# A change to a kernel

A Trainium2 kernel in raw Bass. Each change is traced through the code before it is run; then its result is given, and at the end why.

## The inputs

From the reference program:

~~~python
kernel_name = 'mk_conv_seq_d2_conv_nhwc256_r4_bc0e19'
~~~

The reference program's inputs, by name, type and shape:

~~~text
x: float32 [16, 56, 56, 64]
L0_conv_gamma: float32 [64]
L0_conv_beta: float32 [64]
L1_conv_n1_g: float32 [64]
L1_conv_n1_b: float32 [64]
L1_conv_n2_g: float32 [64]
L1_conv_n2_b: float32 [64]
L1_conv_w1: float32 [2, 8, 8, 8]
L1_conv_b1: float32 [2, 8, 8]
L1_conv_w2: float32 [2, 8, 8, 8]
L1_conv_b2: float32 [2, 8, 8]
L1_conv_mw1: float32 [64, 256]
L1_conv_mb1: float32 [256]
L1_conv_mw2: float32 [256, 64]
L1_conv_mb2: float32 [64]
~~~

## The kernel

This version passes the check below. Parts that the changes do not touch are left out, as marked.

~~~python
from contextlib import ExitStack
import numpy as np
import concourse.bass as bass
from concourse import mybir
F32 = mybir.dt.float32
F32R = mybir.dt.float32r
I32 = mybir.dt.int32
ALU = mybir.AluOpType
ACT = mybir.ActivationFunctionType
AX_X = mybir.AxisListType.X
B, H, W, C = 16, 56, 56, 64
N_TOK = B * H * W
NB = 8
BS = C // NB
HID = 4 * C
# ... lines 16 to 21 stand in the diff
KR = 2 * KF
KHP = (KF + 1) // 2
SPEC = KF * KF
# ... lines 25 to 27 left out
SLICES = 7
SW = W // SLICES
S1, S2, L1, L2, INVW, FIN, B_CHUNKS = 0, 8, 16, 24, 32, 40, 48
A_CHUNKS = 14
BANK_X, BANK_M, BANK_HID = 0, 3, 4
# ... lines 33 to 47 left out
def x_bank(i, k):
    if i == 0:
        return 5 + k % 2
    return BANK_M if i == 1 and k % 2 == 1 else BANK_X
def before_in_bank(banks):
    last = {b: k for k, b in enumerate(banks)}
# ... lines 54 to 56 left out
        last[b] = k
    return out
B_BANK = [(1, 2, 4, 5, 6, 7)[k % 6] if k < L2 else 1 + k % 2 for k in range(B_CHUNKS)]
FIRST_WHITEN = (0, 1, 2, 3, 4, 5, 6)
Y0_DVE = 40
WIDE = 4
ORDER = (4, 0, 1, 2, 3, 5, 6, 7)
WHITEN = (BANK_X,) * 5 + (1, 2)
# ... lines 65 to 82 left out
class MlpChunks:
    def __init__(self, i):
        self.order = mlp_order(i)
        self.at = {what: k for k, what in enumerate(self.order)}
        self.bank = [mlp_bank(i, what) for what in self.order]
        self.before = before_in_bank(self.bank)
        self.act_done = {what: n + 1 for n, what in enumerate(what for what in self.order if what[0] != "out")}
CH_MLP = [MlpChunks(i) for i in range(PAIRS)]
C_CHUNKS = len(CH_MLP[0].order)
# ... lines 92 to 98 stand in the diff
def offsets(cols):
    at, out = 0, {}
    for name, n in cols.items():
        out[name] = (at, at + n)
        at += n
    return out, at
def build(nc, x, consts, params, out):
    c_at, c_n = offsets(CONST_COLS)
    p_at, p_n = offsets(PARAM_COLS)
    x_v = x.rearrange("(t b) h w c -> t (b h) (w c)", b=2)
    out_v = out.rearrange("(t b) h w c -> t (b h) (w c)", b=2)
    with ExitStack() as ctx:
        def sb(name, shape, dtype=F32):
            return ctx.enter_context(nc.sbuf_tensor(name, shape, dtype))
# ... lines 113 to 116 left out
        def cc(name, rows=128):
            return cst[0:rows, c_at[name][0]:c_at[name][1]]
        def pp(name, rows=128):
            return prm[0:rows, p_at[name][0]:p_at[name][1]]
        ident = cc("ident")
# ... lines 122 to 125 left out
        hbias = sb("hbias", [128, 2])
        b1_dc = sb("b1_dc", [128, 2])
# ... lines 128 to 150 stand in the diff
        s_cent, s_gram = sem("s_cent"), sem("s_gram")
        s_first, s_cent_part = [sem(f"s_first{q}") for q in range(4)], sem("s_cent_part")
        s_last = [sem(f"s_last{q}") for q in range(4)]
# ... lines 154 to 164 left out
        mwm_ps = psum[:, BANK_M, 128:128 + HID]
        pilot = sb("pilot", [128, C])
# ... lines 167 to 173 stand in the diff
        pivot_inv = sb("pivot_inv", [C, 2])
        mult = sb("mult", [C, 2])
# ... lines 176 to 187 left out
        xbuf = [xin, ybuf, fbuf, n2]
        cent = [hbuf, rbuf]
        x_in, pe_a, pe_b, pe_c = sem("x_in"), sem("pe_a"), sem("pe_b"), sem("pe_c")
        a_act, whitened = sem("a_act"), sem("whitened")
        b_act, b_dve = sem("b_act"), sem("b_dve")
        c_act, c_dve = sem("c_act"), sem("c_dve")
        ln_step = [sem("ln1_step"), sem("ln2_step")]
        norm1_step = sem("norm1_step")
        r_begun, h0_scaled, p_first, h_scaled = sem("r_begun"), sem("h0_scaled"), sem("p_first"), sem("h_scaled")
        shrunk, y_ready = sem("shrunk"), sem("y_ready")
        h_ready, r_ready = sem("h_ready"), sem("r_ready")
# ... lines 199 to 205 stand in the diff
        y_v = p_y[:].rearrange("p (c m) -> p c m", m=128)
# ... lines 207 to 224 stand in the diff
            t = bank[B_BANK[L1 + k]][:, 0:(z - a) * KF]
            return [(o_v[C * b:C * b + C, half, s, a:z, :], t[C * s:C * s + C, :].rearrange("p (k w) -> p k w", w=KF),
                     pp("fb1")[C * s:C * s + C, half:half + 1]) for s in range(2)]
        with nc.Block() as block:
            @block.sync
            def _(sp):
                def load_for_covariance():
                    for q in range(4):
                        sp.dma_start(xin[:, quarter(q, 2 * C)], x_v[0][:, quarter(q, 2 * C)]).then_inc(s_first[q], 16)
                    sp.dma_start(beta_row[:], params[0:1, p_at["beta"][0]:p_at["beta"][1]]).then_inc(s_beta, 16)
# ... lines 235 to 247 stand in the diff
                def load(p):
                    src = x_v[ORDER[p]]
                    sp.dma_start(xin[:], src).then_inc(x_in, 16)
# ... lines 251 to 257 stand in the diff
                sp.wait_ge(pe_a, A_CHUNKS + 7)
                load(2)
                for i in range(1, PAIRS - 2):
                    sp.wait_ge(pe_a, (i + 1) * A_CHUNKS + 7)
                    load(i + 2)
                    for s in range(SLICES):
                        store(i - 1, s)
# ... lines 265 to 300 stand in the diff
                def residual(i):
                    pool.wait_ge(h_ready, i)
                    for k in range(2):
                        ws = slice(k * WP, (k + 1) * WP)
                        if i > 1:
                            pool.wait_ge(c_dve, (i - 2) * C_DVE + out_done(3 + 3 * k))
                        nc.gpsimd.tensor_tensor(r4[i % 2][:, ws], h_tok[:, ws], y4[:, ws], ALU.add).then_inc(r_ready, 1)
# ... lines 308 to 326 left out
            def _(dve):
# ... lines 328 to 333 left out
                def covariance_and_factor():
                    count = [0]
                    def link(ins, wait=True):
                        ins.then_inc(s_dve, 1)
# ... lines 338 to 343 stand in the diff
                    dve.wait_ge(s_ones, 3)
# ... lines 345 to 352 stand in the diff
                        dve.wait_ge(s_x[t % 4], 16 * (t // 4) + (0 if t % 4 == 0 else 16))
                        if t >= 2:
                            dve.wait_ge(s_gram, t - 1)
                        centred(t, slice(0, WP * CW), slice(0, FREE)).then_inc(s_cent, 1)
                    for q in range(4):
                        if q > 0:
                            dve.wait_ge(s_first[q], 16)
                        centred(0, quarter(q, CW), quarter(q, 2 * C)).then_inc(s_cent_part if q < 3 else s_cent, 1)
# ... lines 361 to 363 left out
                    link(nc.vector.tensor_copy(elim[:, 0, C:2 * C], ident[0:C, 0:C]), wait=False)
# ... lines 365 to 441 left out
                def mean_rstd(i, ln, half=None):
                    count = [1]
                    ws = slice(0, W) if half is None else slice(WP * half, WP * half + WP)
# ... lines 445 to 452 left out
                    mean, dev, var, rstd, t = (small[:, 5 * ln + j, ws] for j in range(5))
# ... lines 454 to 470 left out
                def multiply_rstd(i, k):
                    nc.vector.tensor_tensor(half_w(n2, k), half_w(rf[i % 2], k), bc(small[:, 8, k * WP:(k + 1) * WP], WP),
                                            ALU.mult).then_inc(n2_ready, 1)
                def ln1_stats(i, parts):
                    dve.wait_ge(whitened, (i + 1) * 7)
# ... lines 476 to 479 left out
                def ln1_subtract(i, k):
                    ws = slice(k * WP, (k + 1) * WP)
# ... lines 482 to 493 stand in the diff
                    if i < PAIRS - 2:
# ... lines 495 to 497 left out
                def ev_whiten(i, ks):
# ... lines 499 to 502 left out
                    for k in ks:
# ... lines 504 to 510 stand in the diff
                        dve.wait_ge(pe_b, i * B_CHUNKS + L1 + k + 1)
                        for dst, src, bias in layer_1_parts(k):
                            last = nc.vector.tensor_scalar(dst, src, bias, 0.0, ALU.add, ALU.max)
                        last.then_inc(b_dve, 1)
                def ev_layer_2(i, cs):
                    for c in cs:
                        half, k = c // 4, c % 4
                        dve.wait_ge(pe_b, i * B_CHUNKS + L2 + c + 1)
# ... lines 519 to 521 left out
                        nc.vector.tensor_tensor(
# ... lines 523 to 525 left out
                            ALU.add).then_inc(b_dve, 1)
# ... lines 527 to 529 left out
                def ev_mlp(i, s):
                    k = CH_MLP[i].at["out", s]
# ... lines 532 to 541 stand in the diff
                    for k in ks:
                        if k == 0:
                            dve.wait_ge(r_ready, 2 * i + 1)
# ... lines 545 to 551 stand in the diff
                    last = stat_w(rf[i % 2], range(7 * k, 7 * k + 7))
# ... lines 553 to 606 left out
                def first_h():
                    for k in range(7):
                        dve.wait_ge(whitened, k + 1)
                        last = stat_w(ybuf, range(8 * k, 8 * k + 8))
                    last.then_inc(ln_step[0], 1)
                    mean_rstd(0, 0)
                    late, early = slice(Y0_DVE, W), slice(0, Y0_DVE)
# ... lines 614 to 620 stand in the diff
                    masked_weights()
# ... lines 622 to 629 left out
            def _(pe):
                def covariance():
                    pe.wait_ge(s_ones, 1)
                    pe.wait_ge(s_first[0], 16)
                    nc.tensor.matmul(pil, pilot_w[:], xin[:, 0:C], start=True, stop=True).then_inc(s_pilot, 1)
                    def gram_tile(t):
                        for w in range(WP):
                            if t in (0, PAIRS - 1) and w % 7 == 0 and w < 21:
# ... lines 638 to 644 stand in the diff
                                continue
                            for v in range(2):
                                cols = slice(v * (C + 1), (v + 1) * (C + 1))
                                last = nc.tensor.matmul(gram[C * v:C * v + C, cols], pair[:, 1 + C * v:1 + C * v + C], pair[:, cols],
                                                        start=False, stop=False, skip_group_check=True)
                        last.then_inc(s_gram, 1)
                    for t in range(PAIRS):
                        gram_tile(t)
                        if t == 0:
                            pe.wait_ge(s_beta, 16)
                            pe.wait_ge(s_ones, MEMSETS)
# ... lines 656 to 660 left out
                    pe.wait_ge(a_act, 7)
                    pe.wait_ge(s_dve, DV_GRAM - 1)
                    nc.tensor.matmul(row_ps, gtmp[:, C:C + 1], ident[0:C, 0:C], start=True, stop=True).then_inc(s_pe, 1)
                    pe.wait_ge(s_dve, DV_ROW)
                    nc.tensor.matmul(outer_ps, rowd[:, 0:C], rowd[:, 0:C], start=True, stop=True).then_inc(s_pe, 1)
                def mean_column():
# ... lines 667 to 673 stand in the diff
                    pe.wait_ge(s_mw1, 1)
                    pe.wait_ge(a_act, 2 * 7)
                    for m in range(2):
                        last = nc.tensor.matmul(hb_ps[:, m:m + 1], pp("mw1", C)[:, HH * m:HH * m + HH], pp("b2", C),
# ... lines 678 to 680 left out
                def factor():
                    for k in range(C - 1):
                        j = max(k - 1, 0)
                        rows = elim[:, j % 2, k:k + C + 1]
                        pe.wait_ge(s_dve, DV_COV + 4 * j)
                        one = nc.tensor.matmul(rowk_ps[k % 2], ident[0:C, k:k + 1].broadcast_to((C, C)), rows,
                                               start=True, stop=(k == 0))
                        if k > 0:
                            pe.wait_ge(s_dve, DV_COV + 4 * j + 2)
                            one = nc.tensor.matmul(rowk_ps[k % 2], ahead_v[:, j % 2:j % 2 + 1].broadcast_to((C, C)),
                                                   rows, start=False, stop=True)
# ... lines 692 to 700 left out
                def free_b(i, k):
                    j, earlier = B_BEFORE[k]
                    if earlier:
                        if B_BANK[k] >= BANK_HID and i > 1:
                            pe.wait_ge(c_act, (i - 2) * C_ACT + CH_MLP[i - 2].act_done["hid", SLICES - 1, 1, 1])
                        if i == 0:
                            return bank[B_BANK[k]]
                        i = i - 1
                    if "act" in B_READERS[j]:
                        pe.wait_ge(b_act, i * B_ACT + b_done("act", j))
                    if "dve" in B_READERS[j]:
                        pe.wait_ge(b_dve, i * B_DVE + b_done("dve", j))
                    return bank[B_BANK[k]]
# ... lines 714 to 731 left out
                def transpose_x(i, ks):
                    if 0 in ks:
                        pe.wait_ge(*((x_in, 16 * i) if i > 0 else (s_x[0], 16)))
                    for k in ks:
# ... lines 736 to 744 left out
                        elif i > 1:
                            pe.wait_ge(whitened, (i - 1) * 7 + 5)
# ... lines 747 to 752 left out
                def whiten(i, ks):
                    pe.wait_ge(*((a_act, i * 7 + 7) if i > 0 else (x0_ready, 1)))
                    for k in ks:
                        if i > 0 and 0 < k < 5:
                            pe.wait_ge(whitened, i * 7 + k)
# ... lines 758 to 764 stand in the diff
                    if i == 0:
# ... lines 766 to 789 stand in the diff
                    for k in range(0, 8, 2):
                        part, half = k // 4, k // 2 % 2
                        pe.wait_ge(b_act, i * B_ACT + b_done("act", S2 + 3 if part == 0 else L1 - 1))
                        a, z = L1_PARTS[part]
                        t = [free_b(i, L1 + k + b) for b in range(2)]
                        for s in range(2):
                            for b in range(2):
                                one = nc.tensor.matmul(t[b][:, 0:(z - a) * KF],
# ... lines 798 to 802 left out
                def layer_2(i, c):
# ... lines 804 to 807 left out
                    for j in range(L2_KH[k]):
                        at = (half * KF + 8 * k + j) * KR
# ... lines 810 to 814 left out
                def inv_w(i, ks):
                    for k in ks:
# ... lines 817 to 819 left out
                            last = nc.tensor.matmul(t[:, j * 112:j * 112 + 112], y_v[:, 4 * k + j, :], cc("invw"),
                                                    start=True, stop=True)
                        last.then_inc(pe_b, 1)
                def inv_h(i, k):
                    q, h = k // 2, k % 2
                    pe.wait_ge(b_act, i * B_ACT + b_done("act", INVW + 4 * h + 3))
                    t = [free_b(i, FIN + 2 * k + d) for d in range(2)]
                    for m in range(2):
# ... lines 828 to 834 stand in the diff
                def transpose_n(i, s):
# ... lines 836 to 838 left out
                        pe.wait_ge(n2_ready, 2 * i + 2)
# ... lines 840 to 847 stand in the diff
                    for m, v in ((0, 0), (0, 1), (1, 0), (1, 1)):
                        t = free_c(i, ("hid", s, m, v))
                        nc.tensor.matmul(t[:, 0:4 * ROWS], mw1s[C * v:C * v + C, HH * m:HH * m + HH],
                                         n2T[C * v:C * v + C, s % 2, :], start=True, stop=True).then_inc(pe_c, 1)
                def mlp_out(i, s):
                    t = free_c(i, ("mlp", s))
                    pe.wait_ge(c_act, i * C_ACT + CH_MLP[i].act_done["hid", s, 1, 1])
                    for m in range(2):
                        for v in range(2):
                            last = nc.tensor.matmul(t[C * v:C * v + C, 0:4 * ROWS], pp("mw2")[:, C * m:C * m + C],
                                                    hid[:, s % 2, m, v, :], start=(m == 0), stop=(m == 1))
                    last.then_inc(pe_c, 1)
                def turn_out(i, s):
# ... lines 861 to 868 stand in the diff
                    if s > 0:
# ... lines 870 to 954 left out
                pe.wait_ge(s_ones, MEMSETS)
# ... lines 956 to 962 left out
                last_mlp(PAIRS - 1)
            @block.scalar
            def _(act):
# ... lines 966 to 1003 stand in the diff
                            act.wait_ge(pe_b, i * B_CHUNKS + L1 + k + 1)
                            for dst, src, bias in layer_1_parts(k):
                                last = nc.scalar.activation(dst, src, ACT.Relu, bias=bias)
                            last.then_inc(b_act, 1)
                def ev_inv_w(i, ks):
                    for k in ks:
                        act.wait_ge(pe_b, i * B_CHUNKS + INVW + k + 1)
                        nc.scalar.copy(g_v[:, :, k // 4, :, 4 * (k % 4):4 * (k % 4) + 4],
                                       bank[B_BANK[INVW + k]][:, 0:448].rearrange("p (j w m) -> p m w j", j=4, m=2)).then_inc(b_act, 1)
                def ev_n2(i, s):
                    k = CH_MLP[i].at["n2", s]
# ... lines 1015 to 1021 stand in the diff
                        act.wait_ge(pe_c, i * C_CHUNKS + k + 1)
                        nc.scalar.activation(hid[:, s % 2, m, v, :], bank[CH_MLP[i].bank[k]][:, 0:4 * ROWS], ACT.Gelu,
                                             bias=hbias[:, m:m + 1]).then_inc(c_act, 1)
                def ev_mlp_t(i, s):
                    k = CH_MLP[i].at["mlp", s]
# ... lines 1027 to 1033 stand in the diff
                    ev_n2(i, 0)
                    ev_n2(i, 1)
# ... lines 1036 to 1054 left out
                def step(i, ahead2, behind):
# ... lines 1056 to 1074 left out
                    slice_(2, lambda j: x_next(2, j))
                    slice_(3, first_inv_w)
# ... lines 1077 to 1085 stand in the diff
                act.wait_ge(a_act, 7)
                nc.scalar.activation(xT[:], xT[:], ACT.Identity, bias=negm[:]).then_inc(x0_ready, 1)
                act.wait_ge(s_prm, 16)
                nc.scalar.activation(mw1s[:], pp("mw1"), ACT.Identity, scale=pp("g2")).then_inc(s_mw1, 1)
                nc.scalar.activation(b1_dc[:], pp("b1c"), ACT.Identity, scale=float(W)).then_inc(s_b1, 1)
                act.wait_ge(s_ones, MEMSETS)
# ... lines 1092 to 1098 stand in the diff
                for w in range(Y0_DVE, W):
                    last = nc.scalar.activation(h_tok[:, w], ybuf[:, w * C:(w + 1) * C].rearrange("p (j h) -> p j h", h=2),
                                                ACT.Identity, bias=small[:, 4, w:w + 1], scale=small[:, 3, w:w + 1])
# ... lines 1102 to 1111 left out
MEMSETS = 8
L1_PARTS = [(0, 15), (15, KF)]
L2_OUT = [CH // 2 * (q % 2) + q // 2 for q in range(CH)]
def constants():
    at, n = offsets(CONST_COLS)
    c = np.zeros((128, n), np.float32)
    def put(name, m):
        c[:m.shape[0], at[name][0]:at[name][1]] = m.reshape(m.shape[0], -1)
# ... lines 1120 to 1135 stand in the diff
        rows = slice(KF * s, KF * s + KF)
        inv[0, rows, :, 0] = (wk * cos).T
        inv[0, rows, :, 1] = sign * (wk * sin).T
# ... lines 1139 to 1149 stand in the diff
    for cs, r in ((0, 0), (0, 1), (1, 0), (1, 1)):
        for s, sign in enumerate((1.0, -1.0)):
# ... lines 1152 to 1166 left out
def layout(i):
    at, n = offsets(PARAM_COLS)
    p = np.zeros((128, n), np.float32)
    def put(name, m):
        p[:m.shape[0], at[name][0]:at[name][1]] = m.reshape(m.shape[0], -1)
    def rows(v):
# ... lines 1173 to 1191 left out
    put("mw1", np.tile(mix(i["L1_conv_mw1"]), (2, 1)))
# ... lines 1193 to 1196 left out
    put("mb2", np.tile(i["L1_conv_mb2"], 2).reshape(128, 1))
# ... lines 1198 to 1200 left out
    g1c = np.zeros((2, 2, CH, 2), np.float32)
# ... lines 1202 to 1225 left out
~~~

## The check

Each version is built for the chip and then run in the instruction-level simulator with its race detector on. The run must end, and the outputs must be finite and agree with the reference within bounds. A version can fail by a data race, a semaphore race, a deadlock, NaN or inf, wrong values, a read of memory that it has not written, or a refusal by the build. The simulator fills memory that was never written with NaN and refuses most reads of bytes that still belong to an earlier tile.

## Change 1, to the kernel above

~~~diff
--- before.py
+++ after.py
@@ -16,6 +16,7 @@
 KF = H // 2 + 1
 PAIRS = B // 2
 ROWS = 2 * H
+RP = 128
 FREE = W * C
 WP = W // 2
 CH = C // 2
@@ -92,7 +93,7 @@
 C_ACT, C_DVE = len(CH_MLP[0].act_done), SLICES
 def out_done(s):
     return s + 1
-CONST_COLS = {"ident": 128, "below": C, "minus": C, "f1": 2 * KR, "f2": 4 * KF, "invw": 112, "invh": 2 * ROWS,
+CONST_COLS = {"ident": 128, "below": C, "minus": C, "f1": KR, "f2": KR, "invw": 112, "invh": 2 * RP,
               "mask1": 256, "mask2": 128}
 PARAM_COLS = {"w1": 512, "w2": 256, "mw1": HID, "mw2": 2 * C, "beta": C, "g1": C, "b1": C, "mb2": 1,
               "fb2": 128, "gamma": 1, "g2": 1, "b2": 1, "fb1": 2, "mb1": 2, "g1c": 2, "b1c": 2}
@@ -128,23 +129,23 @@
         negm = sb("negm", [128, 1])
         CW = 130
         xin = sb("xin", [ROWS, FREE])
-        ybuf = sb("ybuf", [ROWS, FREE])
-        hbuf = sb("hbuf", [ROWS, WP * CW])
-        rbuf = sb("rbuf", [ROWS, WP * CW])
-        fbuf = sb("fbuf", [ROWS, FREE])
-        n2 = sb("n2", [ROWS, FREE])
-        xT = sb("xT", [128, WP * ROWS])
+        ybuf = sb("ybuf", [RP, FREE])
+        hbuf = sb("hbuf", [RP, WP * CW])
+        rbuf = sb("rbuf", [RP, WP * CW])
+        fbuf = sb("fbuf", [RP, FREE])
+        n2 = sb("n2", [RP, FREE])
+        xT = sb("xT", [128, WP * RP])
         u_r = sb("u_r", [128, CH * 2 * KR])
         p_y = sb("p_y", [128, CH * 128])
         o_g = sb("o_g", [128, 2 * KF * KR + C - KR])
         n2T = sb("n2T", [128, 2, 4 * ROWS])
         hid = sb("hid", [HH, 2, 2, 2, 4 * ROWS])
-        mlp_t = sb("mlp_t", [128, 4 * ROWS])
-        oslice = sb("oslice", [ROWS, 2, SW * C])
+        mlp_t = sb("mlp_t", [128, 4 * RP])
+        oslice = sb("oslice", [RP, 2, SW * C])
         layer2 = sb("layer2", [128, L2_BUFS, 512])
         clamped = sb("clamped", [128, L2_BUFS, 512])
-        stats = sb("stats", [ROWS, W, 6])
-        small = sb("small", [ROWS, 10, W])
+        stats = sb("stats", [RP, W, 6])
+        small = sb("small", [RP, 10, W])
         psum = ctx.enter_context(nc.psum_tensor("psum", [128, 8, 512], F32))
         s_ident, s_cst, s_prm, s_x = sem("s_ident"), sem("s_cst"), sem("s_prm"), [sem(f"s_x{j}") for j in range(4)]
         s_ones, s_pilot, s_pilot_sb = sem("s_ones"), sem("s_pilot"), sem("s_pilot_sb")
@@ -167,7 +168,7 @@
         pilot_w = sb("pilot_w", [ROWS, 128])
         gtmp = sb("gtmp", [C, C + 1])
         eps_i = sb("eps_i", [C, C])
-        one_row = sb("one_row", [1, ROWS])
+        one_row = sb("one_row", [1, RP])
         beta_row = sb("beta_row", [1, C])
         elim = sb("elim", [C, 2, 2 * C])
         ahead_v = sb("ahead_v", [C, 2])
@@ -199,7 +200,9 @@
         n2_ready = sem("n2_ready")
         stored = [sem("stored0"), sem("stored1")]
         bank = [psum[:, j, :] for j in range(8)]
-        u_v = u_r[0:ROWS, :].rearrange("p (m j) -> p m j", j=CH)
+        u_v = u_r[0:C + H, :].rearrange("p (k b s j) -> p k b s j", b=2, s=2, j=CH)
+        xT_v = xT[:].rearrange("p (w b r) -> p w b r", b=2, r=C)[:, :, :, 0:H]
+        mlp_t_v = mlp_t[:].rearrange("p (w b r) -> p w b r", b=2, r=C)[:, :, :, 0:H]
         g_v = u_r[:, 0:FREE].rearrange("p (m h w j) -> p m h w j", m=2, h=2, w=W)
         p_v = p_y[:, 0:2 * 2 * SPEC].rearrange("p (s h k w) -> p s h k w", s=2, h=2, k=KF)
         o_v = o_g[:, 0:2 * 2 * SPEC].rearrange("p (h k s w) -> p h s k w", h=2, s=2, k=KF)
@@ -207,18 +210,18 @@
         y_w = p_y[:].rearrange("p (h j m) -> p h j m", h=2, j=CH)[:, :, :, 0:KR].rearrange("p h j (b k) -> p h k b j", b=2)
         h_nat = hbuf[:, 0:FREE]
         rf = [rbuf[:, 0:FREE], fbuf[:]]
-        h_w = h_nat.rearrange("p (j m) -> p j m", j=CH)
-        h_tok = h_nat.rearrange("p (j w h) -> p w j h", j=CH, h=2)
+        h_w = h_nat.rearrange("p (j h w) -> p j h w", j=CH, h=2)
+        h_tok = h_nat.rearrange("p (j h w) -> p w j h", j=CH, h=2)
         def quarter(q, cols):
             return slice(q * WP // 4 * cols, (q + 1) * WP // 4 * cols)
         def bc(ap2, n):
-            return ap2.unsqueeze(2).broadcast_to((ROWS, n, C))
+            return ap2.unsqueeze(2).broadcast_to((RP, n, C))
         def row(name, n):
-            return pp(name, ROWS).unsqueeze(1).broadcast_to((ROWS, n, C))
+            return pp(name, RP).unsqueeze(1).broadcast_to((RP, n, C))
         def half_h(k):
-            return h_nat.rearrange("p (j w h) -> p j w h", j=CH, h=2)[:, :, k * WP:(k + 1) * WP, :]
+            return h_w[:, :, :, k * WP:(k + 1) * WP]
         def row_h(name):
-            return pp(name, ROWS).rearrange("p (j h) -> p j h", h=2).unsqueeze(2).broadcast_to((ROWS, CH, WP, 2))
+            return pp(name, RP).unsqueeze(2).broadcast_to((RP, C, W))
         def layer_1_parts(k):
             part, half, b = k // 4, k // 2 % 2, k % 2
             a, z = L1_PARTS[part]
@@ -235,13 +238,13 @@
                     for t in range(1, PAIRS - 1):
                         if t >= 4:
                             sp.wait_ge(s_cent, t - 3)
-                        sp.dma_start(xbuf[t % 4][:], x_v[t]).then_inc(s_x[t % 4], 16)
+                        sp.dma_start(xbuf[t % 4][0:ROWS, :], x_v[t]).then_inc(s_x[t % 4], 16)
                         if t == 3:
                             sp.dma_start(cst[:, 0:c_at["f1"][0]], consts[:, 0:c_at["f1"][0]]).then_inc(s_ident, 16)
                     sp.wait_ge(s_cent, PAIRS - 4)
                     for q in range(4):
                         cols = quarter(q, 2 * C)
-                        sp.dma_start(xbuf[3][:, cols], x_v[PAIRS - 1][:, cols]).then_inc(s_last[q], 16)
+                        sp.dma_start(xbuf[3][0:ROWS, cols], x_v[PAIRS - 1][:, cols]).then_inc(s_last[q], 16)
                     sp.wait_ge(s_gram, PAIRS)
                     sp.dma_start(prm[:], params).then_inc(s_prm, 16)
                     sp.dma_start(cst[:, c_at["f1"][0]:c_n], consts[:, c_at["f1"][0]:c_n]).then_inc(s_cst, 16)
@@ -251,7 +254,9 @@
                 def store(p, s):
                     sp.wait_ge(c_dve, p * C_DVE + out_done(s))
                     o = out_v[ORDER[p]]
-                    sp.dma_start(o[:, s * SW * C:(s + 1) * SW * C], oslice[:, s % 2, :]).then_inc(stored[s % 2], 16)
+                    for b in range(2):
+                        sp.dma_start(o[H * b:H * b + H, s * SW * C:(s + 1) * SW * C],
+                                     oslice[C * b:C * b + H, s % 2, :]).then_inc(stored[s % 2], 16)
                 load_for_covariance()
                 sp.wait_ge(pe_a, 7)
                 load(1)
@@ -265,36 +270,35 @@
                 for p in range(PAIRS - 3, PAIRS):
                     for s in range(SLICES):
                         store(p, s)
-                sp.wait_ge(stored[0], 16 * 4 * PAIRS)
-                sp.wait_ge(stored[1], 16 * 3 * PAIRS)
+                sp.wait_ge(stored[0], 32 * 4 * PAIRS)
+                sp.wait_ge(stored[1], 32 * 3 * PAIRS)
             @block.gpsimd
             def _(pool):
                 nc.gpsimd.memset(pilot_w[:], 1.0 / ROWS).then_inc(s_ones, 1)
                 for t in cent:
-                    nc.gpsimd.memset(t[:].rearrange("p (w k) -> p w k", k=CW)[:, :, 0:CW:CW - 1], 1.0).then_inc(s_ones, 1)
+                    nc.gpsimd.memset(t[0:ROWS, :].rearrange("p (w k) -> p w k", k=CW)[:, :, 0:CW:CW - 1], 1.0).then_inc(s_ones, 1)
                 nc.gpsimd.memset(one_row[:], 1.0).then_inc(s_ones, 1)
                 nc.gpsimd.memset(wy[:], 0.0).then_inc(s_ones, 1)
                 nc.gpsimd.memset(o_g[:], 0.0).then_inc(s_ones, 1)
                 nc.gpsimd.memset(p_y[:], 0.0).then_inc(s_ones, 1)
                 nc.gpsimd.memset(u_r[:], 0.0).then_inc(s_ones, 1)
+                nc.gpsimd.memset(mlp_t[:], 0.0).then_inc(s_ones, 1)
+                nc.gpsimd.memset(xT[:], 0.0).then_inc(s_ones, 1)
                 y4 = ybuf[:].rearrange("p (w j h) -> p w j h", j=CH, h=2)
                 r4 = [t.rearrange("p (w j h) -> p w j h", j=CH, h=2) for t in rf]
                 def scale_and_bias(i):
-                    h4 = h_nat.rearrange("p (j w h) -> p j w h", j=CH, h=2)
-                    g, b = (pp(name, ROWS).rearrange("p (j h) -> p j h", h=2).unsqueeze(2).broadcast_to((ROWS, CH, W, 2))
-                            for name in ("g1", "b1"))
+                    h3 = h_nat.rearrange("p (c w) -> p c w", w=W)
                     pool.wait_ge(norm1_step, 4 * i + 4)
-                    nc.gpsimd.tensor_tensor(h4, h4, g, ALU.mult).then_inc(h_scaled, 1)
+                    nc.gpsimd.tensor_tensor(h3, h3, row_h("g1"), ALU.mult).then_inc(h_scaled, 1)
                     pool.wait_ge(h_scaled, i)
-                    nc.gpsimd.tensor_tensor(h4, h4, b, ALU.add).then_inc(h_ready, 1)
+                    nc.gpsimd.tensor_tensor(h3, h3, row_h("b1"), ALU.add).then_inc(h_ready, 1)
                 def first_residual():
-                    h4 = h_nat.rearrange("p (j w h) -> p j w h", j=CH, h=2)
+                    h3 = h_nat.rearrange("p (c w) -> p c w", w=W)
                     y3, r3 = (t.rearrange("p (w c) -> p w c", c=C) for t in (ybuf[:], rf[0]))
                     pool.wait_ge(norm1_step, 4)
                     nc.gpsimd.tensor_tensor(r3, y3, row("b1", W), ALU.add).then_inc(r_begun, 1)
                     pool.wait_ge(pe_b, S2)
-                    nc.gpsimd.tensor_tensor(h4, h4, pp("g1", ROWS).rearrange("p (j h) -> p j h", h=2).unsqueeze(2)
-                                            .broadcast_to((ROWS, CH, W, 2)), ALU.mult).then_inc(h0_scaled, 1)
+                    nc.gpsimd.tensor_tensor(h3, h3, row_h("g1"), ALU.mult).then_inc(h0_scaled, 1)
                     pool.wait_ge(r_begun, 1)
                     pool.wait_ge(h0_scaled, 1)
                     nc.gpsimd.tensor_tensor(r4[0], r4[0], h_tok, ALU.add).then_inc(r_ready, 1)
@@ -338,6 +342,7 @@
                         count[0] += 1
                         if wait:
                             dve.wait_ge(s_dve, count[0])
+                    nc.vector.memset(bank[7], 0.0)
                     dve.wait_ge(s_pilot, 1)
                     nc.vector.tensor_copy(pilot[:], pil).then_inc(s_pilot_sb, 1)
                     dve.wait_ge(s_pilot_sb, 1)
@@ -345,8 +350,8 @@
                     def centred(t, cols_out, cols_in):
                         n = (cols_in.stop - cols_in.start) // (2 * C)
                         return nc.vector.tensor_tensor(
-                            cent[t % 2][:, cols_out].rearrange("p (w k) -> p w k", k=CW)[:, :, 1:1 + 2 * C].rearrange("p w (t c) -> p w t c", t=2),
-                            xbuf[t % 4][:, cols_in].rearrange("p (w t c) -> p w t c", t=2, c=C),
+                            cent[t % 2][0:ROWS, cols_out].rearrange("p (w k) -> p w k", k=CW)[:, :, 1:1 + 2 * C].rearrange("p w (t c) -> p w t c", t=2),
+                            xbuf[t % 4][0:ROWS, cols_in].rearrange("p (w t c) -> p w t c", t=2, c=C),
                             pilot[0:ROWS, :].unsqueeze(1).unsqueeze(1).broadcast_to((ROWS, n, 2, C)),
                             ALU.subtract)
                     def centre(t):
@@ -482,12 +487,12 @@
                     if i == 1 and k == 0:
                         dve.wait_ge(r_ready, 1)
                     nc.vector.tensor_tensor(h_tok[:, ws], ybuf[:].rearrange("p (w j h) -> p w j h", j=CH, h=2)[:, ws],
-                                            small[:, 0, ws].unsqueeze(2).unsqueeze(2).broadcast_to((ROWS, WP, CH, 2)),
+                                            small[:, 0, ws].unsqueeze(2).unsqueeze(2).broadcast_to((RP, WP, CH, 2)),
                                             ALU.subtract).then_inc(norm1_step, 1)
                 def ln1_rstd(i, k):
                     dve.wait_ge(norm1_step, norm_count(i, 2 * k + 1))
                     nc.vector.tensor_tensor(half_h(k), half_h(k),
-                                            small[:, 3, k * WP:(k + 1) * WP].unsqueeze(1).unsqueeze(3).broadcast_to((ROWS, CH, WP, 2)),
+                                            small[:, 3, k * WP:(k + 1) * WP].unsqueeze(1).unsqueeze(1).broadcast_to((RP, CH, 2, WP)),
                                             ALU.mult).then_inc(norm1_step, 1)
                 def ln2(i):
                     mean_rstd(i, 1)
@@ -504,7 +509,7 @@
                         dve.wait_ge(pe_a, i * A_CHUNKS + 7 + k + 1)
                         nc.vector.tensor_tensor(
                             ybuf[:, k * 512:(k + 1) * 512].rearrange("p (w c) -> p w c", c=C),
-                            bank[WHITEN[k]][0:ROWS, :].rearrange("p (w c) -> p w c", c=C),
+                            bank[WHITEN[k]].rearrange("p (w c) -> p w c", c=C),
                             row("beta", 8), ALU.add).then_inc(whitened, 1)
                 def ev_layer_1(i):
                     for k in L1_DVE:
@@ -532,10 +537,10 @@
                     dve.wait_ge(pe_c, i * C_CHUNKS + k + 1)
                     uses = 4 if s % 2 == 0 else 3
                     if s >= 2 or i > 0:
-                        dve.wait_ge(stored[s % 2], 16 * (i * uses + s // 2))
+                        dve.wait_ge(stored[s % 2], 32 * (i * uses + s // 2))
                     nc.vector.tensor_tensor(
                         oslice[:, s % 2, :].rearrange("p (w h j) -> p w h j", h=2, j=CH),
-                        bank[CH_MLP[i].bank[k]][0:ROWS, :].rearrange("p (w h j) -> p w h j", h=2, j=CH),
+                        bank[CH_MLP[i].bank[k]].rearrange("p (w h j) -> p w h j", h=2, j=CH),
                         rf[i % 2][:, s * SW * C:(s + 1) * SW * C].rearrange("p (w j h) -> p w h j", h=2, j=CH),
                         ALU.add).then_inc(c_dve, 1)
                 def ev_inv_h(i, ks):
@@ -545,7 +550,7 @@
                         dve.wait_ge(pe_b, i * B_CHUNKS + FIN + k + 1)
                         q, h, c2 = k // 4, k // 2 % 2, k % 2
                         r = rf[i % 2].rearrange("p (w d j h) -> p w d j h", j=CH // 2, d=2, h=2)[:, q * WP:(q + 1) * WP, c2, :, h]
-                        nc.vector.tensor_tensor(r, bank[B_BANK[FIN + k]][0:ROWS, 0:7 * C].rearrange("p (w j) -> p w j", w=WP),
+                        nc.vector.tensor_tensor(r, bank[B_BANK[FIN + k]][:, 0:7 * C].rearrange("p (w j) -> p w j", w=WP),
                                                 r, ALU.add).then_inc(b_dve, 1)
                 def ln2_stats(i, k):
                     dve.wait_ge(b_dve, i * B_DVE + b_done("dve", FIN + 4 * (k // 4) + 3))
@@ -614,7 +619,7 @@
                     nc.vector.scalar_tensor_tensor(small[:, 4, late], small[:, 0, late], -1.0, small[:, 3, late],
                                                    ALU.mult, ALU.mult).then_inc(h0_shift, 1)
                     y4 = ybuf[:].rearrange("p (w j h) -> p w j h", j=CH, h=2)
-                    mean, rstd = (small[:, j, early].unsqueeze(2).unsqueeze(2).broadcast_to((ROWS, Y0_DVE, CH, 2)) for j in (0, 3))
+                    mean, rstd = (small[:, j, early].unsqueeze(2).unsqueeze(2).broadcast_to((RP, Y0_DVE, CH, 2)) for j in (0, 3))
                     nc.vector.tensor_tensor(h_tok[:, early], y4[:, early], mean, ALU.subtract).then_inc(h0_sub, 1)
                     dve.wait_ge(h0_sub, 1)
                     nc.vector.tensor_tensor(h_tok[:, early], h_tok[:, early], rstd, ALU.mult).then_inc(norm1_step, 2)
@@ -638,7 +643,7 @@
                                 pe.wait_ge(s_cent_part, w // 7 + (1 if t == 0 else 4))
                             if w == (21 if t in (0, PAIRS - 1) else 0):
                                 pe.wait_ge(s_cent, t + 1)
-                            pair = cent[t % 2][:, w * CW:w * CW + CW]
+                            pair = cent[t % 2][0:ROWS, w * CW:w * CW + CW]
                             if t < WIDE:
                                 last = nc.tensor.matmul(gram, pair[:, 1:1 + 2 * C], pair, start=(t == 0 and w == 0), stop=False,
                                                         skip_group_check=True)
@@ -667,7 +672,7 @@
                     pe.wait_ge(s_dve, DV_COV)
                     nc.tensor.matmul(mcol_ps, rowd[:, 2 * C:4 * C], ident[0:1, 0:1], start=True, stop=True).then_inc(s_negm, 1)
                 def beta_rows(k):
-                    nc.tensor.matmul(bank[FIRST_WHITEN[k]][0:ROWS, :], one_row[:],
+                    nc.tensor.matmul(bank[FIRST_WHITEN[k]], one_row[:],
                                      beta_row[:].unsqueeze(1).broadcast_to((1, 8, C)), start=True, stop=False,
                                      skip_group_check=True)
                 def folded_weights():
@@ -758,7 +763,7 @@
                         t = bank[(WHITEN if i > 0 else FIRST_WHITEN)[k]]
                         for j in range(4):
                             w = 4 * k + j
-                            last = nc.tensor.matmul(t[0:ROWS, j * 128:(j + 1) * 128], xT[:, w * ROWS:(w + 1) * ROWS],
+                            last = nc.tensor.matmul(t[:, j * 128:(j + 1) * 128], xT[:, w * RP:(w + 1) * RP],
                                                     wy[:], start=(i > 0), stop=True, skip_group_check=(i == 0))
                         last.then_inc(pe_a, 1)
                 def dft_h(i):
@@ -766,24 +771,34 @@
                         pe.wait_ge(norm1_step, 4)
                     else:
                         pe.wait_ge(h_ready, i)
-                    for k in range(8):
-                        if i > 1 and k == 2:
+                    for k in range(0, 8, 2):
+                        if i > 1 and k == 4:
                             mlp_out(i - 2, SLICES - 1)
-                        if i > 1 and k == 4:
+                        if i > 1 and k == 6:
                             turn_out(i - 2, SLICES - 1)
-                        t = free_b(i, S1 + k)
-                        for j in range(4):
-                            last = nc.tensor.matmul(t[0:ROWS, j * 2 * KR:(j + 1) * 2 * KR], h_w[:, 4 * k + j, :],
-                                                    cc("f1", ROWS), start=True, stop=True)
-                        last.then_inc(pe_b, 1)
+                        t = [free_b(i, S1 + k + b) for b in range(2)]
+                        for j in range(8):
+                            for b in range(2):
+                                for h in range(2):
+                                    one = nc.tensor.matmul(t[b][C * h:C * h + H, j * KR:(j + 1) * KR],
+                                                           h_w[C * b:C * b + H, 4 * k + j, h, :], cc("f1")[C * b:C * b + H, :],
+                                                           start=True, stop=True)
+                                if j == 7:
+                                    one.then_inc(pe_b, 1)
                 def dft_w(i):
                     pe.wait_ge(b_act, i * B_ACT + b_done("act", S2 - 1))
-                    for k in range(8):
-                        t = free_b(i, S2 + k)
-                        for j in range(min(4, KF - 4 * k)):
-                            last = nc.tensor.matmul(t[:, j * 4 * KF:(j + 1) * 4 * KF], u_r[0:ROWS, (4 * k + j) * 128:(4 * k + j + 1) * 128],
-                                                    cc("f2", ROWS), start=True, stop=True)
-                        last.then_inc(pe_b, 1)
+                    for k in range(0, 8, 2):
+                        t = [free_b(i, S2 + k + h) for h in range(2)]
+                        n = min(8, KF - 4 * k)
+                        for j in range(n):
+                            at = (4 * k + j) * 128
+                            for h in range(2):
+                                for b in range(2):
+                                    one = nc.tensor.matmul(t[h][C * b:C * b + C, j * KR:(j + 1) * KR],
+                                                           u_r[C * h:C * h + H, at + C * b:at + C * b + C], cc("f2")[C * h:C * h + H, :],
+                                                           start=True, stop=True)
+                                if j == n - 1:
+                                    one.then_inc(pe_b, 1)
                 def layer_1(i):
                     if i == 0:
                         pe.wait_ge(s_masked, 6)
@@ -828,7 +843,7 @@
                         g = g_v[:, m, h, q * WP:(q + 1) * WP, :].rearrange("p w j -> p (w j)")
                         for d in range(2):
                             rows = slice(C * d, C * d + KR)
-                            one = nc.tensor.matmul(t[d][0:ROWS, 0:7 * C], cc("invh")[rows, ROWS * m:ROWS * m + ROWS], g[rows],
+                            one = nc.tensor.matmul(t[d][:, 0:7 * C], cc("invh")[rows, RP * m:RP * m + RP], g[rows],
                                                    start=(m == 0), stop=(m == 1))
                             if m == 1:
                                 one.then_inc(pe_b, 1)
@@ -840,8 +855,7 @@
                     t = free_c(i, ("n2", s))
                     for j in range(4):
                         w = 4 * s + j
-                        last = nc.tensor.transpose(t[:, j * ROWS:(j + 1) * ROWS], n2[:, w * 128:w * 128 + 128],
-                                                   ident[0:ROWS, 0:ROWS])
+                        last = nc.tensor.transpose(t[:, j * RP:(j + 1) * RP], n2[:, w * 128:w * 128 + 128], ident)
                     last.then_inc(pe_c, 1)
                 def mlp_in(i, s):
                     pe.wait_ge(c_act, i * C_ACT + CH_MLP[i].act_done["n2", s])
@@ -861,8 +875,7 @@
                     t = free_c(i, ("out", s))
                     pe.wait_ge(c_act, i * C_ACT + CH_MLP[i].act_done["mlp", s])
                     for w in range(SW // 2):
-                        last = nc.tensor.transpose(t[0:ROWS, w * 128:w * 128 + 128],
-                                                   mlp_t[:, w * ROWS:(w + 1) * ROWS], ident)
+                        last = nc.tensor.transpose(t[:, w * 128:w * 128 + 128], mlp_t[:, w * RP:(w + 1) * RP], ident)
                     last.then_inc(pe_c, 1)
                 def mlp(i, s, fill):
                     mlp_in(i, s)
@@ -966,38 +979,32 @@
                 def ev_x(i, ks):
                     for k in ks:
                         act.wait_ge(pe_a, i * A_CHUNKS + k + 1)
-                        nc.scalar.activation(xT[:, k * 4 * ROWS:(k + 1) * 4 * ROWS], bank[x_bank(i, k)][:, 0:4 * ROWS],
+                        nc.scalar.activation(xT_v[:, 4 * k:4 * k + 4], bank[x_bank(i, k)][:, 0:4 * ROWS].rearrange("p (w b r) -> p w b r", b=2, r=H),
                                              ACT.Identity, bias=negm[:]).then_inc(a_act, 1)
                 def ev_dft_h(i):
                     for k in range(8):
-                        if i > 1 and k == 2:
+                        if i > 1 and k == 4:
                             ev_mlp_t(i - 2, SLICES - 1)
                         act.wait_ge(pe_b, i * B_CHUNKS + S1 + k + 1)
-                        nc.scalar.copy(u_v[:, :, 4 * k:4 * k + 4],
-                                       bank[B_BANK[S1 + k]][0:ROWS, 0:8 * KR].rearrange("p (j m) -> p m j", j=4)
-                                       ).then_inc(b_act, 1)
-                def scaled_dft_w(k, n):
-                    t = bank[B_BANK[S2 + k]][:, 0:n * 4 * KF].rearrange("p (k s h w) -> p s h k w", s=2, h=2, w=KF)
-                    for h in range(2):
-                        last = nc.scalar.activation(p_v[:, :, h, 4 * k:4 * k + n, :], t[:, :, h], ACT.Identity,
-                                                    scale=pp("g1c")[:, h:h + 1])
-                        if k == 0:
-                            last.then_inc(p_first, 1)
-                    if k == 0:
-                        act.wait_ge(p_first, 2)
-                        for h in range(2):
-                            last = nc.scalar.activation(p_v[:, 0, h, 0, 0:1], t[:, 0, h, 0, 0:1], ACT.Identity,
-                                                        bias=b1_dc[:, h:h + 1], scale=pp("g1c")[:, h:h + 1])
-                    last.then_inc(b_act, 1)
+                        js = slice(8 * (k // 2), 8 * (k // 2) + 8)
+                        nc.scalar.copy(u_v[:, :, k % 2, :, js], bank[B_BANK[S1 + k]][0:C + H, 0:8 * KR].rearrange(
+                            "p (j k s) -> p k s j", j=8, s=2)).then_inc(b_act, 1)
                 def ev_dft_w(i):
                     for k in range(8):
                         act.wait_ge(pe_b, i * B_CHUNKS + S2 + k + 1)
-                        n = min(4, KF - 4 * k)
-                        if i == 0:
-                            scaled_dft_w(k, n)
+                        h, n = k % 2, min(8, KF - 8 * (k // 2))
+                        t = bank[B_BANK[S2 + k]][:, 0:n * KR].rearrange("p (k s w) -> p s k w", s=2, w=KF)
+                        out = p_v[:, :, h, 8 * (k // 2):8 * (k // 2) + n, :]
+                        if i > 0:
+                            nc.scalar.copy(out, t).then_inc(b_act, 1)
                             continue
-                        t = bank[B_BANK[S2 + k]][:, 0:n * 4 * KF].rearrange("p (k m w) -> p m k w", m=4, w=KF)
-                        nc.scalar.copy(p_v[:, :, :, 4 * k:4 * k + n, :].rearrange("p s h k w -> p (s h) k w"), t).then_inc(b_act, 1)
+                        last = nc.scalar.activation(out, t, ACT.Identity, scale=pp("g1c")[:, h:h + 1])
+                        if k < 2:
+                            last.then_inc(p_first, 1)
+                            act.wait_ge(p_first, k + 1)
+                            last = nc.scalar.activation(out[:, 0, 0, 0:1], t[:, 0, 0, 0:1], ACT.Identity,
+                                                        bias=b1_dc[:, h:h + 1], scale=pp("g1c")[:, h:h + 1])
+                        last.then_inc(b_act, 1)
                 def ev_layer_1(i):
                     for k in range(8):
                         if k not in L1_DVE:
@@ -1015,7 +1022,8 @@
                     act.wait_ge(pe_c, i * C_CHUNKS + k + 1)
                     if s > 1:
                         act.wait_ge(pe_c, i * C_CHUNKS + CH_MLP[i].at["hid", s - 2, 1, 1] + 1)
-                    nc.scalar.copy(n2T[:, s % 2, :], bank[CH_MLP[i].bank[k]][:, 0:4 * ROWS]).then_inc(c_act, 1)
+                    nc.scalar.copy(n2T[:, s % 2, :].rearrange("p (w b r) -> p w b r", b=2, r=H), bank[CH_MLP[i].bank[k]].rearrange(
+                        "p (w b r) -> p w b r", b=2, r=C)[:, :, :, 0:H]).then_inc(c_act, 1)
                 def gelu(i, s, m):
                     for v in range(2):
                         k = CH_MLP[i].at["hid", s, m, v]
@@ -1027,7 +1035,7 @@
                     act.wait_ge(pe_c, i * C_CHUNKS + k + 1)
                     if s > 0:
                         act.wait_ge(pe_c, i * C_CHUNKS + CH_MLP[i].at["out", s - 1] + 1)
-                    nc.scalar.activation(mlp_t[:], bank[CH_MLP[i].bank[k]][:, 0:4 * ROWS], ACT.Identity,
+                    nc.scalar.activation(mlp_t_v, bank[CH_MLP[i].bank[k]][:, 0:4 * ROWS].rearrange("p (w b r) -> p w b r", b=2, r=H), ACT.Identity,
                                          bias=pp("mb2")).then_inc(c_act, 1)
                 def last_mlp(i):
                     ev_mlp_t(i - 1, SLICES - 1)
@@ -1077,9 +1085,11 @@
                     slice_(4, lambda j: ev_inv_w(i, [4 + j]))
                     slice_(5, lambda j: None)
                     slice_(6, lambda j: None)
+                act.wait_ge(s_ones, MEMSETS + 2)
                 for k in range(7):
                     act.wait_ge(pe_a, k + 1)
-                    nc.scalar.copy(xT[:, k * 4 * ROWS:(k + 1) * 4 * ROWS], bank[x_bank(0, k)][:, 0:4 * ROWS]).then_inc(a_act, 1)
+                    nc.scalar.copy(xT_v[:, 4 * k:4 * k + 4],
+                                   bank[x_bank(0, k)][:, 0:4 * ROWS].rearrange("p (w b r) -> p w b r", b=2, r=H)).then_inc(a_act, 1)
                 act.wait_ge(s_negm, 1)
                 nc.scalar.copy(negm[:], mcol_ps).then_inc(s_negm, 1)
                 act.wait_ge(s_negm, 2)
@@ -1092,7 +1102,7 @@
                 act.wait_ge(s_b1, 1)
                 for k in range(7):
                     act.wait_ge(pe_a, 7 + k + 1)
-                    nc.scalar.copy(ybuf[:, k * 512:(k + 1) * 512], bank[FIRST_WHITEN[k]][0:ROWS, :]).then_inc(whitened, 1)
+                    nc.scalar.copy(ybuf[:, k * 512:(k + 1) * 512], bank[FIRST_WHITEN[k]]).then_inc(whitened, 1)
                 ev_x(1, range(7))
                 act.wait_ge(h0_shift, 1)
                 act.wait_ge(whitened, 7)
@@ -1120,16 +1130,13 @@
     pos, k = np.arange(H), np.arange(KF)
     cos = np.cos(2 * np.pi * (np.outer(pos, k) % H) / H)
     sin = np.sin(2 * np.pi * (np.outer(pos, k) % H) / H)
-    f1 = np.zeros((2, H, KF, 2, 2))
-    for b in range(2):
-        f1[b, :, :, b, 0] = cos / H
-        f1[b, :, :, b, 1] = -sin / H
-    put("f1", f1.reshape(ROWS, -1))
-    f2 = np.zeros((W, 2, 2, 2, KF))
-    for h in range(2):
-        f2[:, h, 0, h, :] = cos
-        f2[:, h, 1, h, :] = sin
-    put("f2", f2.reshape(ROWS, -1))
+    f1, f2 = np.zeros((2, 64, KF, 2)), np.zeros((2, 64, 2, KF))
+    f1[:, :H, :, 0] = cos / H
+    f1[:, :H, :, 1] = -sin / H
+    put("f1", f1.reshape(128, -1))
+    f2[:, :W, 0] = cos
+    f2[:, :W, 1] = sin
+    put("f2", f2.reshape(128, -1))
     wk = np.where((k == 0) | (k == KF - 1), 0.5, 1.0)
     inv = np.zeros((2, 64, W, 2))
     for s, sign in enumerate((1.0, -1.0)):
@@ -1139,11 +1146,11 @@
         inv[1, rows, :, 0] = -(wk * sin).T
         inv[1, rows, :, 1] = sign * (wk * cos).T
     put("invw", inv.reshape(128, -1))
-    ih = np.zeros((2, 64, 2, 2, H))
+    ih = np.zeros((2, 64, 2, 2, 64))
     for b in range(2):
         rows = slice(KF * b, KF * b + KF)
-        ih[:, rows, 0, b] = (2 * wk * cos).T / H
-        ih[:, rows, 1, b] = -(2 * wk * sin).T / H
+        ih[:, rows, 0, b, :H] = (2 * wk * cos).T / H
+        ih[:, rows, 1, b, :H] = -(2 * wk * sin).T / H
     put("invh", ih.reshape(128, -1))
     same = np.kron(np.eye(CH // BS), np.ones((BS, BS)))
     m1 = np.zeros((2, 2, CH, 2, 2, 2, CH))
~~~

### Trace

1. The hunks, in order.
   - `RP = 128` is added. `f1` and `f2` become KR = 58 columns each, and `invh` becomes 256.
   - ybuf, hbuf, rbuf, fbuf, n2, oslice, stats, small and one_row grow to 128 rows. xT and mlp_t grow to 128 columns per w pair. xin stays at 112 rows.
   - `u_v`, `xT_v`, `mlp_t_v`, `h_w`, `h_tok`, `half_h` and `row_h` get new layouts.
   - The covariance loads, centring and gram use `[0:ROWS]`.
   - Each store becomes two DMAs, and the `stored` waits use 32.
   - Pool gains memsets of mlp_t and xT. DVE gains `nc.vector.memset(bank[7], 0.0)`.
   - The PE stages dft_h and dft_w are rewritten over bank pairs. beta_rows, whiten, inv_h, transpose_n and turn_out write 128 rows.
   - The ACT evacuations and the constants follow.

2. Covariance loads. `xbuf[t % 4][0:ROWS, :]` receives 112 contiguous rows, and centred, the `cent` memsets and gram all read `[0:ROWS]`. Rows 112 to 127 are not read in this phase, so nothing unwritten enters.

3. Who writes the pad columns of xT? `xT_v` covers r = 0..55 of 64, while whiten reads all `xT[:, w * RP:(w + 1) * RP]`. Pool memsets xT. Its increments on s_ones are pilot_w 1, cent 2 and 3, one_row 4, wy 5, o_g 6, p_y 7, u_r 8, mlp_t 9, xT 10. ACT runs `act.wait_ge(s_ones, MEMSETS + 2)`, which is 10, before the first copy. The activation over `xT[:]` then makes the pads negm, and PE waits x0_ready. For i > 0 the pads keep negm. The pads are finite and ordered; mlp_t is covered by the same wait, and PE reaches it through c_act.

4. Pad rows downstream. beta_rows has M = 128 from `one_row` [1, 128], and whiten writes `t[:, ...]`, so ybuf rows 56..63 and 120..127 become finite. h_tok, rf, stats, small and n2 are then written over all 128 rows. inv_h adds zeros to the pads, because `ih[..., :H]` leaves columns 56..63 zero. No NaN source appears here.

5. h layout. `h_tok` is (j h w) with channel c = 2j + h, and ybuf is (w j h), the same channel order. `row_h` gives (C, W), matching h3 "p (c w)". `half_h` is [128, 32, 2, 28], and the rstd broadcast is (RP, CH, 2, WP). These agree.

6. dft_h trips. k = 0 covers channel pairs 0..7 in chunks 0 and 1 (banks 1 and 2). k = 2 covers 8..15 (banks 4 and 5). k = 6 covers 24..31 in chunks 6 and 7 (banks 1 and 2 again), where free_b waits for chunks 0 and 1. lhsT is [56, 56] and rhs is `cc("f1")[64b:64b+56]` with 58 columns; 8 × 58 = 464 fits a bank. Could two row tiles meet in one bank? Row group b writes only `t[b]`, and the two h outputs are column tiles at 0 and 64. The Trainium skill's PSUM page permits different column tiles in a bank and warns of row tiles; separate banks close this. At j = 7 the h = 1 matmul of each b increments pe_b, chunk k and then k+1.

7. ev_dft_h reads `[0:C + H, 0:464]`, including partitions 56..63, which dft_h does not write. Banks 1, 2, 4, 5 and 6 had 128-row beta_rows or whiten output over all 512 columns. Bank 7 is not in FIRST_WHITEN, and the DVE memset covers it. The values are finite, and u_r rows 56..63 feed no dft_w matmul, whose lhsT is `u_r[C * h:C * h + H]`.

8. Is that memset ordered against PE? It stands before `dve.wait_ge(s_pilot, 1)` and has no increment of its own. VectorE is strict FIFO in the skill, and every gram tile waits on s_cent_part or s_cent from later DVE instructions. Only the pil matmul lacks a DVE wait, since it waits s_ones and s_first[0]. If `pil` were in bank 7 this would be a race. The line that places pil is left out, so the printed lines do not establish one. The question stays partly open.

9. dft_w. n is 8, 8, 8, 5, since `KF - 4 * k` at k = 6 is 5. `at = (4k + j) * 128` selects (b s j), matching u_v's order. Row group h writes only `t[h]`, and b selects the column half. ACT's n is `KF - 8 * (k // 2)`, also 5 at the end. layer_1 part 0 needs frequencies 0..14 after chunk S2 + 3; chunks 0..3 hold 0..15 for both h. p_first rises to 1 and then 2, meeting `k + 1` each time.

10. Does moving mlp_out to k = 4 and turn_out to k = 6 deadlock? ACT copies chunks 0..3, runs ev_mlp_t at k = 4, then waits for chunk 4. PE issues chunks 0..3, mlp_out, chunks 4 and 5, then turn_out. Each wait meets work already queued ahead. The hid evacuations precede ev_dft_h on ACT, so free_b for banks 4 and 5 can return before mlp_out.

11. Transposes. transpose_n writes 4 × 128 = 512 columns, exactly one bank. n2T takes r < 56 from each 64. turn_out transposes [128, 128] blocks of mlp_t, whose pads are zero. ev_mlp reads 128 rows.

12. Stores. The two DMAs add 32 per slice. Slice s waits for `32 * (i * uses + s // 2)`, and its store is issued only after c_dve, so one pair per parity is in flight when that count is awaited. Slice 6 at i = 0 waits 96, after slices 0, 2 and 4. The final waits are 32·4·8 = 1024 and 32·3·8 = 768, the true totals. Two DMAs sharing a semaphore is the hazard the skill warns of, but only the full sum is awaited.

13. Constants and params. f1 and f2 reshape to [128, 58] and invh to [128, 256], matching the slices. `pp(name, RP)` now takes g1, b1 and beta on rows 112..119, which hold real data. The body of `rows(v)` is left out, so whether it fills 128 rows is not visible.

14. Space. xT adds 1792 bytes, mlp_t 256 and one_row 64, and cst drops 336, so growth is about 1.8 KB per partition. The total cannot be formed, because left-out tensors are unknown.

15. Weighing. No printed line yields a fault. The riskiest new access is ACT's read of partitions 56..63, closed by `nc.vector.memset(bank[7], 0.0)` and the 128-row beta_rows. The remaining doubt is that memset against pil, then the parameter rows. A pass is expected.

Verdict before the run: it passes the check (chance of passing: 66 in 100).

### Result

The version passed the check.

## Why change 1 passed

A near version read memory that it had not written, or went out of bounds:

~~~text
RuntimeError: Attempt to read data for psum tensor psum (id: 1) accessed memory that's partially uninitialized
~~~

From that version to this one:

~~~diff
--- before.py
+++ after.py
@@ -343,4 +343,5 @@
                         if wait:
                             dve.wait_ge(s_dve, count[0])
+                    nc.vector.memset(bank[7], 0.0)
                     dve.wait_ge(s_pilot, 1)
                     nc.vector.tensor_copy(pilot[:], pil).then_inc(s_pilot_sb, 1)
~~~

The riskiest new access is ACT's read of `bank[B_BANK[S1 + k]][0:C + H, 0:8 * KR]`. It spans partitions 0 to 119 in one piece, but dft_h writes only `t[b][C * h:C * h + H, ...]`: partitions 0..55 and 64..119. Partitions 56..63 must have been written earlier. S1 chunks use banks 1, 2, 4, 5, 6, 7, 1, 2. The 128-row `beta_rows` and whitening output over `FIRST_WHITEN`, banks 0 to 6, fill all of them except bank 7, which chunk 5 uses.

The differing line, `nc.vector.memset(bank[7], 0.0)`, fills that bank. Without it the run stopped on a psum read that was "partially uninitialized". The message names neither instruction nor bank, so `ev_dft_h` at k = 5 of the first pair is the likely read.

The rule, that a PSUM read must touch only written bytes, comes from the check and the message. The values in rows 56..63 must be finite, but otherwise do not matter: dft_w takes `u_r[C * h:C * h + H, ...]`. Before the change the read and the write both covered `[0:ROWS]`, so no gap existed. On a chip the near version would probably read stale, unused values; not run.

The trace in hindsight. Step 7 decided it: it found partitions 56..63, listed the banks that whitening fills, and named the memset for bank 7. One false detail stands in step 1: "small and one_row grow to 128 rows". `one_row` is `[1, RP]`, one row of 128 columns, as step 4 has it. Step 8 left the memset's order against the `pil` matmul open because pil's bank is left out; step 10's claim that the hid evacuations precede `ev_dft_h`, step 13's doubt about `rows(v)` and step 14's total also rest on left-out lines. The pass settles these for the checker only.

To carry over. When a PSUM evacuation is widened to span a gap between two partition blocks that matmuls write separately, list each bank it reads and find who first wrote the gap's partitions in that bank, over all the columns that it reads.
